# A change to a kernel

A Trainium2 kernel in Tile. Each change is traced through the code before it is run; then its result is given, and at the end why.

## The kernel

This version passes the check below. Parts that the changes do not touch are left out, as marked.

~~~python
from contextlib import ExitStack
import concourse.bass as bass
import concourse.tile as tile
from concourse import mybir
from concourse.bass import ds
from concourse.masks import make_identity
from concourse._compat import with_exitstack
F32 = mybir.dt.float32
I32 = mybir.dt.int32
AF = mybir.ActivationFunctionType
ALU = mybir.AluOpType
AX = mybir.AxisListType
PSUM = bass.MemoryType.PSUM
DRAM = bass.MemoryType.DRAM
P = 128
D = 128
GT = 8
GE = GT * P
W = 128
WG = 512
GL = 4
# ... lines 22 to 28 stand in the diff
    batches = []
    n0 = 0
    while n0 < n_nodes:
        nt = min(NB, (n_nodes - n0) // P)
        rows = P if nt else n_nodes - n0
        nt = max(nt, 1)
        batches.append((n0, rows, nt))
        n0 += rows * nt
    return batches
def last_groups(n_nodes, n_edges):
    ng = -(-n_edges // GE)
    ends = [n0 + rows * nt for n0, rows, nt in batches_of(n_nodes)]
    return [min(ng - 1, -(-(end * n_edges // n_nodes + SLACK) // GE)) for end in ends]
def starts_needed(n_nodes, n_edges):
    ng = -(-n_edges // GE)
    need = [0] * ng
    for (n0, rows, nt), e in zip(batches_of(n_nodes), last_groups(n_nodes, n_edges)):
        for g in range(e + 1, ng):
            need[g] = n0 + rows * nt
    return need
@with_exitstack
def kernel_body(
    ctx: ExitStack,
    tc: tile.TileContext,
    n_edges: int,
    x: bass.AP,
    src_t: bass.AP,
    dst_t: bass.AP,
    ef_t: bass.AP,
    need: bass.AP,
    w_rel_t: bass.AP,
    w_root_t: bass.AP,
    b_rel: bass.AP,
    we1: bass.AP,
    be1: bass.AP,
    we2: bass.AP,
    be2: bass.AP,
    wn1: bass.AP,
    bn1: bass.AP,
    wn2: bass.AP,
    bn2: bass.AP,
    out: bass.AP,
):
    nc = tc.nc
    N = x.shape[0]
    EF = ef_t.shape[0]
    NT = src_t.shape[1]
    NG = NT // GT
    NW = -(-N // WG)
    assert NG <= 512 and N + W <= NW * WG
    batches = batches_of(N)
    ready = last_groups(N, n_edges)
    NBT = len(batches)
    def rows_of(ap, n0, rows, nt):
        return ap[n0 : n0 + rows * nt, :].rearrange("(t p) d -> p t d", p=rows)
    def all_rows(t, rows, nt):
        return t.unsqueeze(1).to_broadcast([P, NB, D])[:rows, :nt, :]
    const = ctx.enter_context(tc.tile_pool(name="const", bufs=1))
    dram = ctx.enter_context(tc.tile_pool(name="dram", bufs=1, space=DRAM))
    def single(shape, name, dtype=F32):
        return const.tile(shape, dtype, name=name)
    h0_d = dram.tile([N, D], F32, name="h0_d")
    h1_d = dram.tile([N, D], F32, name="h1_d")
    agg = single([P, NW * WG], "agg")
    keep = single([P, -(-N // P), D], "keep")
    src_sb = single([P, NT], "src_sb", I32)
    rel = single([P, NG, GT], "rel")
    base_i = single([1, NG], "base_i", I32)
    bad_i = single([1, 1], "bad_i", I32)
    w_root_sb, w_rel_sb = single([D, D], "w_root_sb"), single([D, D], "w_rel_sb")
    we1_sb, we2_sb = single([EF, D], "we1_sb"), single([D, D], "we2_sb")
    wn1_sb, wn2_sb = single([D, D], "wn1_sb"), single([D, D], "wn2_sb")
    be1_sb, bn1_sb = single([D, 1], "be1_sb"), single([D, 1], "bn1_sb")
    be2_sb = single([P, D], "be2_sb")
    b_rel_r, bn2_r = single([1, NB, D], "b_rel_r"), single([1, NB, D], "bn2_r")
    ident, iota = single([P, P], "ident"), single([P, WG], "iota")
    eps, ones_c, ones_r = single([P, 1], "eps"), single([P, 1], "ones_c"), single([1, P], "ones_r")
    with (
        tc.tile_pool(name="fast", bufs=1) as fp,
        tc.tile_pool(name="fast_ps", bufs=1, space=PSUM) as pp,
# ... lines 109 to 142 stand in the diff
            if sem not in sems:
                sems[sem], counts[sem] = tc.alloc_semaphore(f"s_{sem}"), 0
            ins.then_inc(sems[sem], by)
            counts[sem] += by
            return sem, counts[sem]
        def at(engine, *needs):
            best = {}
            for need_ in needs:
                if need_ is not None:
                    best[need_[0]] = max(best.get(need_[0], 0), need_[1])
            for sem, n in best.items():
# ... lines 154 to 201 stand in the diff
            at(V, inc(ins, "dve"))
            for t in range(n):
                ins = V.bn_aggr(mv_[:rows, t, :], st_[:rows, t, :])
            at(A, inc(ins, "dve"))
            ins = A.activation(sd_[:rows, :n], mv_[:rows, :n, 1], AF.Sqrt, bias=eps[:rows])
            return inc(ins, "act")
        def scales(n, rows, mv_, sd_, rs_, nm_, deviations):
            at(V, deviations)
            ins = V.reciprocal(rs_[:rows, :n], sd_[:rows, :n])
            at(V, inc(ins, "dve"))
            ins = V.scalar_tensor_tensor(
                nm_[:rows, :n], mv_[:rows, :n, 0], -1.0, rs_[:rows, :n], op0=ALU.mult, op1=ALU.mult
            )
            return inc(ins, "dve")
        def normalized(h, xr, n, rows, rs_, nm_):
            for t in range(n):
                ins = A.activation(
                    h[:rows, t, :], xr[:rows, t, :], AF.Relu,
# ... lines 220 to 342 stand in the diff
        def node_keep(b):
            n0, rows, nt = batches[b]
            t0 = n0 // P
            at(V, done["h1", b])
            ins = V.tensor_add(keep[:rows, t0 : t0 + nt, :], op[:rows, :nt, :], h1[b % 2][:rows, :nt, :])
            done["keep", b] = inc(ins, "dve")
        def node_hidden(b):
# ... lines 350 to 358 stand in the diff
            t0 = n0 // P
            at(T, done["hid2", b])
            T.matmul(op[:rows, :nt, :], ones_r[:, :rows], bn2_r[:, :nt, :], start=True, stop=False)
            for t in range(nt):
                ins = T.matmul(
                    op[:rows, t, :], hid2[0][:, t * rows : (t + 1) * rows], wn2_sb,
# ... lines 365 to 376 stand in the diff
            ins = S.dma_start(out=dst_i, in_=dst_t.rearrange("p (g t) -> p g t", t=GT))
            done["dst"] = inc(ins, "dst", 16)
            if first < NT:
                ins = S.dma_start(out=src_sb[:, first:], in_=src_t[:, first:])
            done["src", 1] = inc(ins, "src1", 16) if first < NT else done["src", 0]
            done["need"] = inc(S.dma_start(out=need_f, in_=need), "need", 16)
            for t, ap_ in (
                (w_root_sb, w_root_t), (w_rel_sb, w_rel_t), (we1_sb, we1), (we2_sb, we2),
                (wn1_sb, wn1), (wn2_sb, wn2), (be1_sb, be1), (bn1_sb, bn1),
                (be2_sb, be2.to_broadcast([P, D])),
                (b_rel_r, b_rel.unsqueeze(1).to_broadcast([1, NB, D])),
                (bn2_r, bn2.unsqueeze(1).to_broadcast([1, NB, D])),
            ):
                done["const"] = inc(A.dma_start(out=t, in_=ap_), "const", 16)
            ins = G.iota(
                iota, pattern=[[1, WG]], base=0, channel_multiplier=0,
                allow_small_or_imprecise_dtypes=True,
            )
            done["iota"] = inc(ins, "pool")
            at(G, inc(G.memset(ident, 0.0), "pool"))
            ins = G.affine_select(
                out=ident, in_=ident, compare_op=ALU.not_equal, fill=1.0, base=0,
                pattern=[[-1, P]], channel_multiplier=1,
            )
            done["ident"] = inc(ins, "pool")
            V.memset(eps, EPS)
            V.memset(ones_c, 1.0)
            done["ones"] = inc(V.memset(ones_r, 1.0), "dve")
            at(A, done["ones"])
            at(V, done["iota"])
            V.tensor_copy(io, iota[:, :W])
            at(V, done["dst"])
            V.tensor_copy(base_i, dst_i[0:1, :, 0])
            ins = V.tensor_copy(base_f, dst_i[0:1, :, 0])
            at(T, inc(ins, "dve"), done["ones"])
            ins = T.matmul(b4[:, :NG], ones_r, base_f, start=True, stop=True)
            base_ps = inc(ins, "pe")
            at(V, base_ps)
            ins = V.tensor_sub(rel, dst_i, b4[:, :NG].unsqueeze(2).to_broadcast([P, NG, GT]))
            done["rel"] = inc(ins, "dve")
            done["agg"] = inc(V.memset(agg, 0.0), "dve")
            def check_a():
                room = keep.rearrange("p t d -> p (t d)")[:, : NT].rearrange("p (g t) -> p g t", t=GT)
                at(V, done["rel"], done["need"])
                ins = V.tensor_scalar(room, rel, 0.0, None, op0=ALU.is_ge)
                at(V, inc(ins, "dve"))
                ins = V.scalar_tensor_tensor(room, rel, float(W), room, op0=ALU.is_lt, op1=ALU.mult)
                at(V, inc(ins, "dve"))
                V.tensor_reduce(inside_n, room, AX.XY, ALU.add)
                ins = V.tensor_tensor(count, base_f, need_f, ALU.is_lt)
                at(V, inc(ins, "dve"))
                ins = V.tensor_reduce(total[:, 1:2], count, AX.X, ALU.add)
                at(T, inc(ins, "dve"))
                ins = T.matmul(b4[0:1, :1], ones_c, inside_n, start=True, stop=True)
                done["inside"] = inc(ins, "pe")
            def check_b():
                at(V, done["inside"])
                ins = V.tensor_scalar(total[:, 0:1], b4[0:1, :1], -1.0, float(n_edges), op0=ALU.mult, op1=ALU.add)
# ... lines 435 to 497 stand in the diff
        tc.tile_pool(name="slow_ps", bufs=1, space=PSUM) as pp,
    ):
        def norm_relu(xt, rows, nt):
            st = sp.tile([P, NB, 6], F32, name="st")
            mv = sp.tile([P, NB, 2], F32, name="mv")
            for t in range(nt):
                nc.vector.bn_stats(st[:rows, t, :], xt[:rows, t, :])
                nc.vector.bn_aggr(mv[:rows, t, :], st[:rows, t, :])
            sd = sp.tile([P, NB], F32, name="sd")
            nc.scalar.activation(sd[:rows, :nt], mv[:rows, :nt, 1], AF.Sqrt, bias=eps[:rows])
            rs = sp.tile([P, NB], F32, name="rs")
            nc.vector.reciprocal(rs[:rows, :nt], sd[:rows, :nt])
            nm = sp.tile([P, NB], F32, name="nm")
            nc.vector.scalar_tensor_tensor(
                nm[:rows, :nt], mv[:rows, :nt, 0], -1.0, rs[:rows, :nt], op0=ALU.mult, op1=ALU.mult
            )
            h = sp.tile([P, NB, D], F32, name="h")
            for t in range(nt):
                nc.scalar.activation(
                    h[:rows, t, :], xt[:rows, t, :], AF.Relu,
                    bias=nm[:rows, t : t + 1], scale=rs[:rows, t : t + 1],
                )
            return h
        def all_edges(h_d, weighted):
            nc.vector.memset(agg, 0.0)
            with tc.For_i(0, NG, 1) as g:
                idx = sp.tile([P, GT], I32, name="idx")
                nc.sync.dma_start(out=idx, in_=src_t[:, ds(g * GT, GT)])
                to_i = sp.tile([P, GT], I32, name="to_i")
                nc.sync.dma_start(out=to_i, in_=dst_t[:, ds(g * GT, GT)])
                to = sp.tile([P, GT], F32, name="to")
                nc.vector.tensor_copy(to, to_i)
                hs = sp.tile([P, GT, D], F32, name="hs")
                for t in range(GT):
                    nc.gpsimd.indirect_dma_start(
                        out=hs[:, t, :], out_offset=None, in_=h_d,
                        in_offset=bass.IndirectOffsetOnAxis(ap=idx[:, t : t + 1], axis=0),
                    )
                if weighted:
                    ef = sp.tile([EF, GE], F32, name="ef")
                    nc.sync.dma_start(out=ef, in_=ef_t[:, ds(g * GE, GE)])
                    for c in range(0, GT, NB):
                        hp = pp.tile([P, NB * P], F32, name="hp")
                        nc.tensor.matmul(
                            hp, we1_sb, ef[:, c * P : (c + NB) * P], start=True, stop=True
                        )
                        hid = sp.tile([P, NB * P], F32, name="hid")
                        nc.scalar.activation(hid, hp, AF.Silu, bias=be1_sb)
                        wp = pp.tile([P, NB, D], F32, name="wp")
                        for t in range(NB):
                            nc.tensor.matmul(
                                wp[:, t, :], hid[:, t * P : (t + 1) * P], we2_sb,
                                start=True, stop=True,
                            )
                        msg = sp.tile([P, NB, D], F32, name="msg")
                        nc.vector.tensor_add(msg, wp, all_rows(be2_sb, P, NB))
                        nc.vector.tensor_mul(hs[:, c : c + NB, :], msg, hs[:, c : c + NB, :])
                for w in range(NW):
                    off = sp.tile([P, GT], F32, name="off")
                    nc.vector.tensor_scalar_add(off, to, float(-w * WG))
                    oh = sp.tile([P, GT, WG], F32, name="oh")
                    nc.vector.tensor_tensor(
                        oh,
                        iota.unsqueeze(1).to_broadcast([P, GT, WG]),
                        off.unsqueeze(2).to_broadcast([P, GT, WG]),
                        ALU.is_equal,
                    )
                    ap = pp.tile([P, WG], F32, name="ap")
                    for t in range(GT):
                        nc.tensor.matmul(
                            ap, hs[:, t, :], oh[:, t, :], start=(t == 0), stop=(t == GT - 1)
                        )
                    part = agg[:, w * WG : (w + 1) * WG]
                    nc.vector.tensor_add(part, part, ap)
        bad = nc.values_load(bad_i[0:1, 0:1], min_val=0, max_val=NT * P + NG)
        with tc.If(bad > 0):
            for n0, rows, nt in batches:
                xt = sp.tile([P, NB, D], F32, name="xt")
                nc.sync.dma_start(out=xt[:rows, :nt, :], in_=rows_of(x, n0, rows, nt))
                h = norm_relu(xt, rows, nt)
                nc.sync.dma_start(out=rows_of(h0_d, n0, rows, nt), in_=h[:rows, :nt, :])
                tp = pp.tile([P, NB, P], F32, name="tp")
                for t in range(nt):
                    nc.tensor.transpose(tp[:, t, :rows], h[:rows, t, :], ident[:rows, :rows])
                hT = sp.tile([P, NB, P], F32, name="hT")
                nc.scalar.copy(hT[:, :nt, :rows], tp[:, :nt, :rows])
                rp = pp.tile([P, NB, D], F32, name="rp")
                nc.tensor.matmul(
                    rp[:rows, :nt, :], ones_r[:, :rows], b_rel_r[:, :nt, :], start=True, stop=False
                )
                for t in range(nt):
                    nc.tensor.matmul(
                        rp[:rows, t, :], hT[:, t, :rows], w_root_sb, start=False, stop=(t == nt - 1)
                    )
                nc.vector.tensor_add(
                    keep[:rows, n0 // P : n0 // P + nt, :], rp[:rows, :nt, :], xt[:rows, :nt, :]
                )
            all_edges(h0_d, False)
            for n0, rows, nt in batches:
                op = pp.tile([P, NB, D], F32, name="op")
                for t in range(nt):
                    s = n0 + t * rows
                    nc.tensor.matmul(
                        op[:rows, t, :], agg[:, s : s + rows], w_rel_sb, start=True, stop=True
                    )
                kt = keep[:rows, n0 // P : n0 // P + nt, :]
                nc.vector.tensor_add(kt, op[:rows, :nt, :], kt)
                h = norm_relu(keep[:, n0 // P : n0 // P + nt, :], rows, nt)
                nc.sync.dma_start(out=rows_of(h1_d, n0, rows, nt), in_=h[:rows, :nt, :])
                nc.vector.tensor_add(kt, kt, h[:rows, :nt, :])
            all_edges(h1_d, True)
            for n0, rows, nt in batches:
                m = rows * nt
                hp = pp.tile([P, NB * P], F32, name="hp")
                nc.tensor.matmul(hp[:, :m], wn1_sb, agg[:, n0 : n0 + m], start=True, stop=True)
                hid = sp.tile([P, NB * P], F32, name="hid")
                nc.scalar.activation(hid[:, :m], hp[:, :m], AF.Silu, bias=bn1_sb)
                op = pp.tile([P, NB, D], F32, name="op")
                nc.tensor.matmul(
                    op[:rows, :nt, :], ones_r[:, :rows], bn2_r[:, :nt, :], start=True, stop=False
                )
                for t in range(nt):
                    nc.tensor.matmul(
                        op[:rows, t, :], hid[:, t * rows : (t + 1) * rows], wn2_sb,
                        start=False, stop=(t == nt - 1),
                    )
                ot = sp.tile([P, NB, D], F32, name="ot")
                nc.vector.tensor_add(
                    ot[:rows, :nt, :], op[:rows, :nt, :], keep[:rows, n0 // P : n0 // P + nt, :]
                )
                nc.sync.dma_start(out=rows_of(out, n0, rows, nt), in_=ot[:rows, :nt, :])
def kernel(**inputs):
# ... lines 630 to 633 left out
    n_edges = a["src"].shape[0]
    pad = -n_edges % GE
    def by_tile(v, fill):
        return np.pad(v, (0, pad), constant_values=fill).reshape(-1, P).T
    arrays = {
        "x": a["x"],
        "src_t": by_tile(a["src"], 0),
        "dst_t": by_tile(a["dst"], -1),
        "ef_t": np.pad(a["edge_attr_50"].T, ((0, 0), (0, pad))),
        "need": np.array([starts_needed(a["x"].shape[0], n_edges)], np.float32),
        "w_rel_t": a["L0_gnn_W_rel"].T,
        "w_root_t": a["L0_gnn_W_root"].T,
# ... lines 646 to 657 left out
    args = [
        nc.dram_tensor(k, v.shape, mybir.dt.from_np(v.dtype), kind="ExternalInput").ap()
        for k, v in arrays.items()
    ]
    args.append(nc.dram_tensor("out_x", a["x"].shape, F32, kind="ExternalOutput").ap())
    with tile.TileContext(nc) as tc:
        kernel_body(tc, n_edges, *args)
    r = run_bass_kernel_spmd(nc, [arrays], core_ids=[0])
    return r.results[0]["out_x"]
~~~

## The check

Each version is built for the chip and then run in the instruction-level simulator with its race detector on. The run must end, and the outputs must be finite and agree with the reference within bounds. A version can fail by a data race, a semaphore race, a deadlock, NaN or inf, wrong values, a read of memory that it has not written, or a refusal by the build. The simulator fills memory that was never written with NaN and refuses most reads of bytes that still belong to an earlier tile. Tile gives a tile its slot at its first write; tiles of one tag take their slots in the order in which the code first writes them, while other ready work may be reordered; a deadlock over slots is found when the kernel is built.

## Change 1, to the kernel above

~~~diff
--- before.py
+++ after.py
@@ -22,7 +22,8 @@
 NB = 4
 HB = 6
 OB = 3
-EB = 2
+EG = 2
+FG = 16
 SLACK = 3 * GE // 2
 EPS = 1e-5
 def batches_of(n_nodes):
@@ -109,34 +110,34 @@
     ):
         def many(n, shape, name, dtype=F32):
             return [fp.tile(shape, dtype, name=f"{name}{i}") for i in range(n)]
-        dst_i, = many(1, [P, NG, GT], "dst_i", I32)
         base_f, need_f, count = (many(1, [1, NG], n)[0] for n in ("base_f", "need_f", "count"))
         inside_n, = many(1, [P, 1], "inside_n")
         total, = many(1, [1, 2], "total")
         hs = many(HB, [P, GT, D], "hs")
         oh = many(OB, [P, GT, W], "oh")
-        ef = many(EB, [EF, GE], "ef")
-        hid = many(2, [P, NB * P], "hid")
+        ef = many(2, [P, EG * GE], "ef")
+        dst_i = ef[1][:, :NT].bitcast(I32).rearrange("p (g t) -> p g t", t=GT)
+        hid = many(2, [P, GT * P], "hid")
         st, mv = many(2, [P, NB, 6], "st"), many(2, [P, NB, 2], "mv")
         sd, rs, nm = many(2, [P, NB], "sd"), many(2, [P, NB], "rs"), many(2, [P, NB], "nm")
-        stn, = many(1, [P, NB, 6], "stn")
-        mvn, = many(1, [P, NB, 2], "mvn")
-        sdn, rsn, nmn = (many(1, [P, NB], n)[0] for n in ("sdn", "rsn", "nmn"))
+        stn, mvn = many(2, [P, NB, 6], "stn"), many(2, [P, NB, 2], "mvn")
+        sdn, rsn, nmn = (many(2, [P, NB], n) for n in ("sdn", "rsn", "nmn"))
         xt = many(3, [P, NB, D], "xt")
-        h0 = many(1, [P, NB, D], "h0")
-        hT = many(3, [P, NB, P], "hT")
-        h1 = many(2, [P, NB, D], "h1")
+        hT = many(1, [P, NB, P], "hT")
+        h0 = many(3, [P, NB, D], "h0")
+        h1 = h0[:2]
         hid2 = many(1, [P, NB * P], "hid2")
-        ot = many(2, [P, NB, D], "ot")
-        io_b, ap0, ap1, b3, b4, b5, b6, b7 = (
-            pp.tile([P, WG], F32, name=f"bank{i}") for i in range(8)
-        )
+        ot = xt
+        assert NT <= EG * GE
+        io_b, ap0, ap1, b3 = (pp.tile([P, WG], F32, name=f"bank{i}") for i in range(4))
+        hp_b, wp_b = (pp.tile([P, 2 * WG], F32, name=f"pair{i}") for i in range(2))
         io, ap = io_b[:, :W], [ap0[:, :W], ap1[:, :W]]
-        wp = [b.rearrange("p (t d) -> p t d", d=D) for b in (b3, b4)]
-        tp = b3.rearrange("p (t d) -> p t d", d=P)
-        op = b5.rearrange("p (t d) -> p t d", d=D)
-        hp = [b6, b7]
-        AB, WB = len(ap), len(wp)
+        op = b3.rearrange("p (t d) -> p t d", d=D)
+        wp = wp_b.rearrange("p (t d) -> p t d", d=D)
+        tp = wp_b[:, :WG].rearrange("p (t d) -> p t d", d=P)
+        rp = wp_b[:, WG:].rearrange("p (t d) -> p t d", d=D)
+        b4 = hp_b[:, :WG]
+        AB = len(ap)
         V, A, T, G, S = nc.vector, nc.scalar, nc.tensor, nc.gpsimd, nc.sync
         sems, counts, seen, done = {}, {}, {}, {}
         def inc(ins, sem, by=1):
@@ -154,48 +155,34 @@
                 if n > seen.get((engine.engine, sem), 0):
                     seen[engine.engine, sem] = n
                     engine.wait_ge(sems[sem], n)
-        halves = []
-        tiles_of, last = {}, {}
-        for g in range(NG):
-            for c in range(2):
-                n = max(0, min(NB, -(-(n_edges - g * GE) // P) - c * NB))
-                tiles_of[g, c] = n
-                if n:
-                    last[g] = c
-                    halves.append((g, c))
-        place = {k: i for i, k in enumerate(halves)}
+        tiles_of = [min(GT, -(-(n_edges - g * GE) // P)) for g in range(NG)]
         def fetch(layer, g):
-            for t in range(GT):
-                c = t // NB
-                if t - c * NB >= tiles_of[g, c]:
-                    continue
-                if t == 0:
-                    k = layer * NG + g
-                    at(G, done["src", 0 if g < 8 else 1], done.get(("ap", k - HB)))
-                    if layer:
-                        at(G, *(done["h1 out", b] for b in range(max(0, NBT - 2), NBT)))
+            k = layer * NG + g
+            at(G, done["src", 0 if g < 8 else 1], done.get(("ap", k - HB)))
+            if layer:
+                at(G, *(done["h1 out", b] for b in range(max(0, NBT - 2), NBT)))
+            elif g >= FG:
+                at(G, *(done["h0 out", b] for b in range(max(0, NBT - 3), NBT)))
+            for t in range(tiles_of[g]):
                 ins = G.indirect_dma_start(
-                    out=hs[(layer * NG + g) % HB][:, t, :], out_offset=None,
-                    in_=h1_d if layer else x,
+                    out=hs[k % HB][:, t, :], out_offset=None,
+                    in_=h1_d if layer else x if g < FG else h0_d,
                     in_offset=bass.IndirectOffsetOnAxis(
                         ap=src_sb[:, g * GT + t : g * GT + t + 1], axis=0
                     ),
                 )
-                done["hs", layer, g, c] = inc(ins, f"hs{(layer * NG + g) % HB}_{c}", 16)
-        def rows_in(layer, g):
-            return hs[(layer * NG + g) % HB]
+                done["hs", k] = inc(ins, f"hs{k % HB}", 16)
         def compare(layer, g):
-            n = tiles_of[g, 0] + tiles_of[g, 1]
+            n = tiles_of[g]
             k = layer * NG + g
             at(V, done.get(("ap", k - OB)), done["rel"])
-            ins = V.tensor_tensor(
+            return V.tensor_tensor(
                 oh[k % OB][:, :n, :],
                 io.unsqueeze(1).to_broadcast([P, n, W]),
                 rel[:, g, :n].unsqueeze(2).to_broadcast([P, n, W]),
                 ALU.is_equal,
             )
-            done["oh", k] = inc(ins, "dve")
-        def stats(layer, xr, n, rows, st_, mv_, sd_, free):
+        def stats(xr, n, rows, st_, mv_, sd_, free):
             at(V, *free)
             for t in range(n):
                 ins = V.bn_stats(st_[:rows, t, :], xr[:rows, t, :])
@@ -220,123 +207,139 @@
                     bias=nm_[:rows, t : t + 1], scale=rs_[:rows, t : t + 1],
                 )
             return inc(ins, "act")
-        def norm_a(i):
-            g, c = halves[i]
-            xr = rows_in(0, g)[:, c * NB : (c + 1) * NB, :]
-            b = i % 2
-            done["sd", i] = stats(
-                0, xr, tiles_of[g, c], P, st[b], mv[b], sd[b],
-                (done["hs", 0, g, c], done.get(("h", i - 2))),
-            )
-        def norm_b(i):
-            g, c = halves[i]
-            xr = rows_in(0, g)[:, c * NB : (c + 1) * NB, :]
-            b, n = i % 2, tiles_of[g, c]
-            at(A, scales(n, P, mv[b], sd[b], rs[b], nm[b], done["sd", i]))
-            done["h", i] = normalized(xr, xr, n, P, rs[b], nm[b])
+        def norm(g):
+            for c in range(0, tiles_of[g], NB):
+                n = min(NB, tiles_of[g] - c)
+                xr = hs[g % HB][:, c : c + NB, :]
+                b = c // NB
+                dev = stats(xr, n, P, st[b], mv[b], sd[b], (done["hs", g], done.get(("h", b))))
+                at(A, scales(n, P, mv[b], sd[b], rs[b], nm[b], dev))
+                done["h", b] = normalized(xr, xr, n, P, rs[b], nm[b])
+            done["h of", g] = done["h", b]
         def load(g):
-            n = (tiles_of[g, 0] + tiles_of[g, 1]) * P
-            if g >= EB:
-                at(S, done["hp", place[g - EB, last[g - EB]]])
-            ins = S.dma_start(out=ef[g % EB][:, :n], in_=ef_t[:, g * GE : g * GE + n])
-            done["ef", g] = inc(ins, f"ef{g % EB}", 16)
-        def hidden(i):
-            g, c = halves[i]
-            n = tiles_of[g, c] * P
-            at(T, done["ef", g], done.get(("hid", i - 2)), done["const"])
-            ins = T.matmul(
-                hp[i % 2][:, :n], we1_sb, ef[g % EB][:, c * NB * P : c * NB * P + n],
-                start=True, stop=True,
-            )
-            done["hp", i] = inc(ins, "pe")
-            at(A, done["hp", i], done.get(("wp", i - 2)))
-            ins = A.activation(hid[i % 2][:, :n], hp[i % 2][:, :n], AF.Silu, bias=be1_sb)
-            done["hid", i] = inc(ins, "act")
-            if c == last[g] and g + EB < NG:
-                load(g + EB)
-        def weigh(i):
-            g, c = halves[i]
-            n = tiles_of[g, c]
-            at(T, done["hid", i], done.get(("msg", i - WB)), done["hT free"])
+            n = min(EG, NG - g)
+            e = ef[g // EG % 2]
+            at(S, done.get(("hp", g - EG - 1)))
+            ins = S.dma_start(out=e[:EF, : n * GE], in_=ef_t[:, g * GE : (g + n) * GE])
+            done["ef", g // EG] = inc(ins, f"ef{g // EG % 2}", 16)
+        def hidden(g):
+            n = tiles_of[g] * P
+            if g % EG == 0:
+                load(g)
+            at(T, done["ef", g // EG], done.get(("hid", g - 1)), done["const"])
+            e = ef[g // EG % 2][:EF, g % EG * GE : (g % EG + 1) * GE]
+            for c in range(0, n, WG):
+                m = min(WG, n - c)
+                ins = T.matmul(hp_b[:, c : c + m], we1_sb, e[:, c : c + m], start=True, stop=True)
+            done["hp", g] = inc(ins, "pe")
+            at(A, done["hp", g], done.get(("wp", g - 2)))
+            ins = A.activation(hid[g % 2][:, :n], hp_b[:, :n], AF.Silu, bias=be1_sb)
+            done["hid", g] = inc(ins, "act")
+        def weigh(g):
+            n = tiles_of[g]
+            at(T, done["hid", g], done.get(("msg", g - 1)), done["keep", NBT - 1])
             for t in range(n):
                 ins = T.matmul(
-                    wp[i % WB][:, t, :], hid[i % 2][:, t * P : (t + 1) * P], we2_sb,
-                    start=True, stop=True,
-                )
-            done["wp", i] = inc(ins, "pe")
-            w = wp[i % WB][:, :n, :]
-            h = rows_in(1, g)[:, c * NB : c * NB + n, :]
-            at(V, done["wp", i])
-            ins = V.tensor_add(w, w, all_rows(be2_sb, P, n))
-            at(V, inc(ins, "dve"), done["hs", 1, g, c])
-            done["msg", i] = inc(V.tensor_mul(h, w, h), "dve")
-        def scatter(layer, i):
-            g, c = halves[i]
+                    wp[:, t, :], hid[g % 2][:, t * P : (t + 1) * P], we2_sb, start=True, stop=True
+                )
+            done["wp", g] = inc(ins, "pe")
+            compare(1, g)
+            at(V, done["wp", g])
+            w, h = wp[:, :n, :], hs[(NG + g) % HB][:, :n, :]
+            ins = V.tensor_add(w, w, be2_sb.unsqueeze(1).to_broadcast([P, n, D]))
+            at(V, inc(ins, "dve"), done["hs", NG + g])
+            done["msg", g] = inc(V.tensor_mul(h, w, h), "dve")
+        def scatter(layer, g):
             k = layer * NG + g
-            at(T, done["msg", i] if layer else done["h", i], done["oh", k], done.get(("add", k - AB)))
-            for t in range(tiles_of[g, c]):
+            if layer:
+                at(T, done["msg", g])
+            else:
+                at(T, done["h of", g] if g < FG else done["hs", k], done["oh", k])
+            at(T, done.get(("add", k - AB)))
+            for t in range(tiles_of[g]):
                 ins = T.matmul(
-                    ap[k % AB], rows_in(layer, g)[:, c * NB + t, :], oh[k % OB][:, c * NB + t, :],
-                    start=(c == 0 and t == 0), stop=(c == last[g] and t == tiles_of[g, c] - 1),
-                )
-            if c == last[g]:
-                done["ap", k] = inc(ins, "pe")
+                    ap[k % AB], hs[k % HB][:, t, :], oh[k % OB][:, t, :],
+                    start=(t == 0), stop=(t == tiles_of[g] - 1),
+                )
+            done["ap", k] = inc(ins, "pe")
         firsts = {}
         def add(layer, g):
             k = layer * NG + g
             if g % GL == 0:
-                _, firsts[k // 1] = nc.values_load_multi_w_load_instructions(
+                _, firsts[k] = nc.values_load_multi_w_load_instructions(
                     base_i[0:1, g : min(g + GL, NG)],
                     engines=[mybir.EngineType.DVE], min_val=0, max_val=N - 1,
                 )
             at(V, done["ap", k], done.get(("add", k - 1)), done["agg"])
             window = agg[:, ds(firsts[k - g % GL][g % GL], W)]
             done["add", k] = inc(V.tensor_add(window, window, ap[k % AB]), "dve")
+            return done["add", k]
         def node_load(b):
             n0, rows, nt = batches[b]
-            at(S, done.get(("x1", b - 3)))
+            at(S, done.get(("kept", b - 3)))
             ins = S.dma_start(out=xt[b % 3][:rows, :nt, :], in_=rows_of(x, n0, rows, nt))
             done["xt", b] = inc(ins, f"xt{b % 3}", 16)
         def node_root(b):
             n0, rows, nt = batches[b]
-            xr = xt[b % 3]
-            dev = stats(0, xr, nt, rows, stn, mvn, sdn, (done["xt", b], done.get("nodes act")))
-            at(A, scales(nt, rows, mvn, sdn, rsn, nmn, dev), done.get(("tp", b - 1)))
-            at(T, normalized(h0[0], xr, nt, rows, rsn, nmn), done.get(("hT", b - 1)), done["ident"])
+            t0 = n0 // P
+            xr, h = xt[b % 3], h0[b % 3]
+            dev = stats(xr, nt, rows, stn[0], mvn[0], sdn[0], (done["xt", b], done.get("h0")))
+            at(A, scales(nt, rows, mvn[0], sdn[0], rsn[0], nmn[0], dev))
+            at(A, done.get(("h0 out", b - 3)), done.get(("tp", b - 3)))
+            done["h0"] = normalized(h, xr, nt, rows, rsn[0], nmn[0])
+            at(S, done["h0"])
+            ins = S.dma_start(out=rows_of(h0_d, n0, rows, nt), in_=h[:rows, :nt, :])
+            done["h0 out", b] = inc(ins, f"h0out{b % 3}", 16)
+            at(T, done["h0"], done.get(("hT", b - 1)), done["ident"])
             for t in range(nt):
-                ins = T.transpose(tp[:, t, :rows], h0[0][:rows, t, :], ident[:rows, :rows])
+                ins = T.transpose(tp[:, t, :rows], h[:rows, t, :], ident[:rows, :rows])
             done["tp", b] = inc(ins, "pe")
-            at(A, done["tp", b], done.get(("op", b - 3)))
-            done["hT", b] = inc(A.copy(hT[b % 3][:, :nt, :rows], tp[:, :nt, :rows]), "act")
-            done["nodes act"] = done["hT", b]
+        def node_root_b(b):
+            n0, rows, nt = batches[b]
+            t0 = n0 // P
+            at(A, done["tp", b], done.get(("rp", b - 1)))
+            done["hT", b] = inc(A.copy(hT[0][:, :nt, :rows], tp[:, :nt, :rows]), "act")
+            at(T, done["hT", b], done.get(("kept", b - 1)), done["const"], done["ones"], done["checked"])
+            T.matmul(
+                rp[:rows, :nt, :], ones_r[:, :rows], b_rel_r[:, :nt, :], start=True, stop=False
+            )
+            for t in range(nt):
+                ins = T.matmul(
+                    rp[:rows, t, :], hT[0][:, t, :rows], w_root_sb, start=False, stop=(t == nt - 1)
+                )
+            done["rp", b] = inc(ins, "pe")
+        def node_root_c(b):
+            n0, rows, nt = batches[b]
+            t0 = n0 // P
+            at(V, done["rp", b])
+            ins = V.tensor_add(
+                keep[:rows, t0 : t0 + nt, :], rp[:rows, :nt, :], xt[b % 3][:rows, :nt, :]
+            )
+            done["kept", b] = inc(ins, "dve")
         def node_sum(b):
             n0, rows, nt = batches[b]
-            at(T, done["hT", b], done["add", ready[b]], done.get(("keep", b - 1)), done["const"], done["ones"])
-            T.matmul(
-                op[:rows, :nt, :], ones_r[:, :rows], b_rel_r[:, :nt, :], start=True, stop=False
-            )
+            t0 = n0 // P
+            at(T, done["add", ready[b]], done.get(("keep", b - 1)), done["const"])
             for t in range(nt):
                 s = n0 + t * rows
-                T.matmul(op[:rows, t, :], agg[:, s : s + rows], w_rel_sb, start=False, stop=False)
-                ins = T.matmul(
-                    op[:rows, t, :], hT[b % 3][:, t, :rows], w_root_sb, start=False, stop=(t == nt - 1)
-                )
+                ins = T.matmul(op[:rows, t, :], agg[:, s : s + rows], w_rel_sb, start=True, stop=True)
             done["op", b] = inc(ins, "pe")
-            at(V, done["op", b])
+            at(V, done["op", b], done["kept", b])
             o = op[:rows, :nt, :]
-            ins = V.tensor_add(o, o, xt[b % 3][:rows, :nt, :])
-            done["x1", b] = inc(ins, "dve")
+            ins = V.tensor_add(o, o, keep[:rows, t0 : t0 + nt, :])
             done["dev", b] = stats(
-                0, op, nt, rows, stn, mvn, sdn, (done["x1", b], done.get("nodes act"))
+                op, nt, rows, stn[1], mvn[1], sdn[1], (inc(ins, "dve"), done.get(("h1", b - 1)))
             )
             ins = V.memset(agg[:, n0 : n0 + rows * nt], 0.0)
             done["agg"] = inc(ins, "dve")
         def node_norm(b):
             n0, rows, nt = batches[b]
-            at(A, scales(nt, rows, mvn, sdn, rsn, nmn, done["dev", b]), done.get(("h1 out", b - 2)),
-               done.get(("keep", b - 2)))
-            done["h1", b] = normalized(h1[b % 2], op, nt, rows, rsn, nmn)
-            done["nodes act"] = done["h1", b]
+            at(A, scales(nt, rows, mvn[1], sdn[1], rsn[1], nmn[1], done["dev", b]))
+            if b < 2:
+                at(A, *(done["h0 out", b] for b in range(max(0, NBT - 3), NBT)))
+            else:
+                at(A, done["h1 out", b - 2], done["keep", b - 2])
+            done["h1", b] = normalized(h1[b % 2], op, nt, rows, rsn[1], nmn[1])
             at(S, done["h1", b])
             ins = S.dma_start(out=rows_of(h1_d, n0, rows, nt), in_=h1[b % 2][:rows, :nt, :])
             done["h1 out", b] = inc(ins, f"h1out{b % 2}", 16)
@@ -350,9 +353,9 @@
             n0, rows, nt = batches[b]
             m = rows * nt
             at(T, done["add", NG + ready[b]], done.get(("ot", b - 1)), done["keep", NBT - 1])
-            ins = T.matmul(b5[:, :m], wn1_sb, agg[:, n0 : n0 + m], start=True, stop=True)
+            ins = T.matmul(b3[:, :m], wn1_sb, agg[:, n0 : n0 + m], start=True, stop=True)
             at(A, inc(ins, "pe"), done.get(("out mm", b - 1)))
-            ins = A.activation(hid2[0][:, :m], b5[:, :m], AF.Silu, bias=bn1_sb)
+            ins = A.activation(hid2[0][:, :m], b3[:, :m], AF.Silu, bias=bn1_sb)
             done["hid2", b] = inc(ins, "act")
         def node_out(b):
             n0, rows, nt = batches[b]
@@ -365,12 +368,12 @@
                     start=False, stop=(t == nt - 1),
                 )
             done["out mm", b] = inc(ins, "pe")
-            at(V, done["out mm", b], done.get(("out", b - 2)))
-            o = ot[b % 2][:rows, :nt, :]
+            at(V, done["out mm", b], done.get(("out", b - 3)))
+            o = ot[b % 3][:rows, :nt, :]
             ins = V.tensor_add(o, op[:rows, :nt, :], keep[:rows, t0 : t0 + nt, :])
             done["ot", b] = inc(ins, "dve")
             at(S, done["ot", b])
-            done["out", b] = inc(S.dma_start(out=rows_of(out, n0, rows, nt), in_=o), f"out{b % 2}", 16)
+            done["out", b] = inc(S.dma_start(out=rows_of(out, n0, rows, nt), in_=o), f"out{b % 3}", 16)
         with tc.tile_critical():
             first = min(8, NG) * GT
             done["src", 0] = inc(S.dma_start(out=src_sb[:, :first], in_=src_t[:, :first]), "src0", 16)
@@ -435,63 +438,59 @@
                 at(V, inc(ins, "dve"))
                 ins = V.tensor_add(total[:, 0:1], total[:, 0:1], total[:, 1:2])
                 at(V, inc(ins, "dve"))
-                done["hT free"] = inc(V.tensor_copy(bad_i, total[:, 0:1]), "dve")
+                done["checked"] = inc(V.tensor_copy(bad_i, total[:, 0:1]), "dve")
             beside = {0: {}, 1: {}}
-            def plan(layer, i, what):
-                beside[layer].setdefault(min(max(i, 0), len(halves)), []).append(what)
-            plan(0, 4, check_a)
-            plan(0, 6, check_b)
-            before = len(halves)
-            roots = []
-            for b in reversed(range(NBT)):
-                before = min(2 * ready[b] - 4, before - 4)
-                roots.append((b, before))
-            for b, i in reversed(roots):
-                plan(0, i - 6, lambda b=b: node_load(b))
-                plan(0, i, lambda b=b: node_root(b))
+            def plan(layer, g, what):
+                beside[layer].setdefault(min(max(g, 0), NG), []).append(what)
+            plan(0, 0, check_a)
+            plan(0, 0, check_b)
             for b in range(NBT):
-                i = place.get((ready[b] + 1, 0), len(halves)) + 1
-                plan(0, i, lambda b=b: node_sum(b))
-                plan(0, i + 1, lambda b=b: node_norm(b))
-                plan(0, i + 2, lambda b=b: node_keep(b))
-                plan(1, i, lambda b=b: node_hidden(b))
-                plan(1, i + 1, lambda b=b: node_out(b))
+                plan(0, b // 2, lambda b=b: node_root(b))
+                plan(0, b // 2, lambda b=b: node_root_b(b))
+                plan(0, b // 2, lambda b=b: node_root_c(b))
+                plan(0, b // 2, lambda b=b: node_load(b + 3) if b + 3 < NBT else None)
+            for b in range(NBT):
+                for layer, parts in ((0, (node_sum, node_norm, node_keep)), (1, (node_hidden, node_out))):
+                    for j, part in enumerate(parts):
+                        plan(layer, ready[b] + 2 + j, lambda b=b, part=part: part(b))
+            for b in range(min(3, NBT)):
+                node_load(b)
             for layer in range(2):
-                k = layer * NG
-                for g in range(min(HB, NG)):
-                    fetch(layer, g)
-                for g in range(min(OB - 1, NG)):
-                    compare(layer, g)
-                if layer:
-                    for i in range(min(3, len(halves))):
-                        hidden(i)
-                        if i < 2:
-                            weigh(i)
-                for i, (g, c) in enumerate(halves):
+                fetch(layer, 0)
+                if not layer:
+                    done["oh", 0] = inc(compare(0, 0), "dve")
+                else:
+                    for g in range(min(2, NG)):
+                        hidden(g)
+                    weigh(0)
+                for g in range(NG):
+                    k = layer * NG + g
+                    if g + 1 < NG:
+                        fetch(layer, g + 1)
                     if not layer:
-                        norm_a(i)
-                    if c == 0 and g + OB - 1 < NG:
-                        compare(layer, g + OB - 1)
-                    if c == (0 if not layer else last[g]) and g:
-                        add(layer, g - 1)
-                    if not layer:
-                        norm_b(i)
-                    elif i + 3 < len(halves):
-                        hidden(i + 3)
-                    scatter(layer, i)
-                    if layer and i + 2 < len(halves):
-                        weigh(i + 2)
-                    if c == last[g] and g + HB < NG:
-                        fetch(layer, g + HB)
-                    for what in beside[layer].get(i, ()):
+                        if g + 1 < NG:
+                            ins = compare(0, g + 1)
+                        if g:
+                            done["oh", k + 1] = add(0, g - 1)
+                        elif g + 1 < NG:
+                            done["oh", k + 1] = inc(ins, "dve")
+                        if g < FG:
+                            norm(g)
+                        scatter(0, g)
+                    else:
+                        if g:
+                            add(1, g - 1)
+                        if g + 2 < NG:
+                            hidden(g + 2)
+                        scatter(1, g)
+                        if g + 1 < NG:
+                            weigh(g + 1)
+                    for what in beside[layer].get(g, ()):
                         what()
-                    if not layer and i == len(halves) - 8:
-                        for g_ in range(min(EB, NG)):
-                            load(g_)
                 add(layer, NG - 1)
-                for what in beside[layer].get(len(halves), ()):
+                for what in beside[layer].get(NG, ()):
                     what()
-            for b in range(max(0, NBT - 2), NBT):
+            for b in range(max(0, NBT - 3), NBT):
                 at(S, done["out", b])
     with (
         tc.tile_pool(name="slow", bufs=1) as sp,
~~~

### Trace

1. The hunks in order.
 - Constants: `EB` goes; `EG = 2` and `FG = 16` come.
 - Buffers: `dst_i` becomes a view of `ef[1]`, `h1 = h0[:2]`, `ot = xt`, `hT` drops to one, `h0` grows to three. PSUM becomes four single banks and two pairs; `tp`, `rp` and `wp` share one pair, `b4` and `hp_b` the other.
 - Edge work goes by group instead of by half. The `hs` semaphores go from two per slot to one, and `compare` loses its own increment.
 - Groups from 16 on gather normalized rows from `h0_d`. Node work writes `h0_d` and puts the root term in `keep`.
 - `node_hidden`/`node_out`: `b3`, and three output slots.
 - The plan and the main loop are rewritten.

2. Space. PSUM is 4 banks + 2 × 2 banks = 8, the exact capacity. In SBUF per partition, `ef` goes from 2 × 4 KiB to 2 × 8 KiB and `hid` from 4 to 8 KiB, so +12 KiB. `hT` gives back 4, `h1` 4, `ot` 4 and `dst_i` NT × 4 bytes, while `h0` takes 4. Net growth is about 4 KiB less NT × 4 bytes, plus small statistics tiles. N and NT are not printed, so the total cannot be formed. The growth is small or negative.

3. Operand legality. `hp_b[:, c : c + m]` with `c` 0 or 512 keeps each matmul in one bank, and `wp[:, t, :]` is 128 columns, four per bank. The Silu reads 1024 columns over two banks; the Trainium skill's page of advanced details says trn2 reads several PSUM banks in one instruction. `tensor_add(w, w, be2...)` has one PSUM input and an fp32 PSUM output. `e` starts at partition 0, like `we1_sb`. All are legal.

4. Is `dst_i` overwritten early? Its readers are the two base copies and `tensor_sub(rel, dst_i, ...)`, all on Vector. `ef[1]` is first loaded by `load(2)`, called from `hidden(2)` in trip 0 of layer 1. `done.get(("hp", -1))` is None, so that load has no direct wait. Sync's queue has already waited for `done["h1", b]`, an ACT count behind Vector scales issued after `rel`. That chain closes it. Later, `load(4)` waits `hp 1`, the last reader of `ef[0]`, and `load(6)` waits `hp 3`.

5. `hs` semaphores. Up to eight gathers add 8 × 16 = 128 to `hs{k % 6}`, and the recorded count is the total, so no wait is for a partial value. The next fetch into the slot waits `("ap", k - 6)`. That matmul waited for normalization or `msg`, and those for the earlier gathers. For g ≥ 16, `done["hs", k]` is waited by Tensor itself. No other increments can meet a wait.

6. `oh` without its own increment. Before the loop `compare(0,0)` increments into `done["oh",0]`, and in trip 0 `compare(0,1)` into `done["oh",1]`. Trip 1: `compare(0,2)`, then `done["oh", 2] = add(0,0)`. The add is later on Vector, a strict FIFO by the PSUM page of the Trainium skill, and it retires after the compare. In the last trip there is no compare, and key NG is written but never read, because layer 1 waits `msg`, issued after `compare(1,g)`. Reuse of `oh` waits `ap k-3`, emitted earlier: `compare(0,g+1)` needs `ap g-2`.

7. `norm`. For c = 0 and 4, b = 0 and 1. `stats` waits `("h", b)`, the ACT use of that statistics set in the previous group. `"h of"` is the last half's count, and ACT is FIFO, so it covers both halves.

8. `tp`/`rp`/`wp`. Transposes of batch b wait `hT b-1`, so ACT has left bank 0 of the pair. `rp` matmuls wait `kept b-1`, so Vector has left bank 1. Single `hT` waits `rp b-1`. Layer 1's first `wp` waits `done["keep", NBT - 1]`, after every `kept`, and each `kept` follows `rp`, which follows the ACT copy. Thereafter `msg g-1`. No bank is shared by two engines at once.

9. `b4` in `hp_b`. `check_b` reads it on Vector; Tensor waits `done["checked"]` in `node_root_b`, before any `hidden`. Then each `hidden` waits `hid g-1`. `hid[g % 2]` waits `wp g-2`: `hidden(g+2)` in trip g needs `wp g`, emitted in trip g-1.

10. `h1` over `h0`. `node_norm(0)` and `(1)` wait the last three `h0 out`, covering all three slots, since each earlier store of a slot was waited by `done.get(("h0 out", b - 3))`. The transposes that read those slots were waited by ACT through `tp`. These keys must exist: roots are emitted in trip b // 2, `node_norm(0)` in trip `ready[0] + 3`. With 16 edges a node, `ready[0]` = ceil(9728 / 1024) = 10, so trip 13, enough for 28 batches. `fetch(0,16)` runs at the top of trip 15 and needs roots by trip 14, hence 30 batches. N is not printed; at about 10000 nodes there are about 21 batches. It closes for such sizes but cannot be closed exactly.

11. Does `fetch` read `h0_d` before it is stored? `elif g >= FG` waits the last three stores, whose slot chain covers the earlier ones. All N rows are written by the batches.

12. `keep` as scratch. `check_a` uses `keep` as `room` in trip 0, ahead of the roots in the same list. `check_b` waits for `inside`, after the reduction of `room`, so `kept` writes follow. Later `node_sum` waits `done["kept", b]` before reading.

13. `xt` as `ot`. Layer 1's writes are on Vector, after `kept`. ACT's reads of `xt` came before the transposes, hence before `kept`. Slot reuse waits `("out", b - 3)`, and the end waits for three stores. `node_load(b + 3)` is emitted after `node_root_c(b)` and waits `kept b`.

14. Does `node_sum(b+1)` ever precede `node_keep(b)`, so that `done.get(("keep", b))` is silently None? Keep lies at `ready[b] + 4`, the next sum at `ready[b+1] + 2`, so a gap of two groups suffices, since the list order is by b. Full batches at 16 edges a node are 8 groups apart. Short batches come last, where `SLACK` pushes `ready` toward NG-1 and everything clamps to NG in batch order. `node_hidden(b+1)` needs a gap of one. It closes for such density.

15. Deadlock. Every wait names a count already issued in program order, and each queue follows that order, so no cycle forms. Sync's `load` and output stores obey this too.

16. Arithmetic. The sum is bias + root + x in `keep`, then agg × W_rel added; only the association differs. `rp` starts once over its columns, then accumulates. `op` uses start and stop per disjoint tile. The `agg` memset comes after `op` and before layer 1's adds.

17. Weighing: no fault is met on the printed lines. The riskiest access is `h1` written into `h0` slots, closed by the three `h0 out` waits and ACT's `tp` waits. What remains is the dependence on unseen N and edge count in steps 2, 10 and 14. The forecast is that it passes.

Verdict before the run: it passes the check (chance of passing: 80 in 100).

### Result

The version passed the check.

## Why change 1 passed

A near version failed with a data race:

~~~text
RaceCondition: Single-core race (core 0)
READ(xt0_128) without proper synchronization with prior op WRITE(xt0_128) that updates s_xt0 to 32, but this READ only waited on s_xt0 >= 16. The prior op is SDMA packets on HWDGE queue of SP (qSPDynamicHW) engines 0,1,2,3,4,5,6,7,8,9,10,11,12,13,14,15 (#8 on engine 0).
Prior Instruction I-331 :  SP DMACopy out=[dt.float32@xt0_128_set:[[512, 128], [128, 4], [1, 128]]] in=[dt.float32@in_x_set+196608:[[128, 128], [16384, 4], [1, 128]]] queue=qSPDynamicHW mode=Copy oob_is_err=True cce_op=AluOpType.bypass single_packet=False ant_dge_precooked=True  update:S[s_xt0]+=16
[cut]
~~~

From that version to this one:

~~~diff
--- before.py
+++ after.py
@@ -447,7 +447,7 @@
             for b in range(NBT):
                 plan(0, b // 2, lambda b=b: node_root(b))
-                plan(0, b // 2, lambda b=b: node_load(b + 3) if b + 3 < NBT else None)
                 plan(0, b // 2, lambda b=b: node_root_b(b))
                 plan(0, b // 2, lambda b=b: node_root_c(b))
+                plan(0, b // 2, lambda b=b: node_load(b + 3) if b + 3 < NBT else None)
             for b in range(NBT):
                 for layer, parts in ((0, (node_sum, node_norm, node_keep)), (1, (node_hidden, node_out))):
~~~

The riskiest spot is the reuse of `xt[b % 3]`. `node_root_c(b)` now reads `xt[b % 3]` last, and `node_load(b + 3)` overwrites that slot. The load's only guard is `at(S, done.get(("kept", b - 3)))`, and `at` skips a None. So the wait exists only if `node_root_c(b)` is emitted before `node_load(b + 3)`. The passing code plans the load right after `node_root_c(b)` in the `beside` list of trip `b // 2`, and the main loop runs that list in order.

The near version planned the load right after `node_root`. At that moment `("kept", 0)` was not in `done`, so Sync issued the load of batch 3 with no such wait. The message fits: the source offset 196608 is 1536 × 128, row 1536, the fourth batch of 512 rows, and this second load raises `s_xt0` to 32. Vector had waited only for 16, in `stats`. The reader is cut; it is likely the `tensor_add` of `node_root_c(0)`, which would mix batch 3's rows into batch 0's residual. The rule that decides is the code's own: `done.get` gives a wait only for work already emitted. The message confirms it.

The other reuses close as well: `h1` over `h0` waits the last three `h0 out`, and `dst_i` is read before `ef[1]` is first loaded.

On a chip. No chip run of this version is shown, and a pass in the simulator leaves that open.

The trace in hindsight. Step 13 decided it: "`node_load(b + 3)` is emitted after `node_root_c(b)` and waits `kept b`" is exactly the order the near version lacked. Step 17 ranked another reuse as riskiest, yet its closing lines are right.



Steps 2, 10 and 14 depended on node and edge counts that are not printed. The pass settles, for the tested input, that the space fits, that the `h0 out` keys exist when read, and that each `keep` is emitted in time. Other sizes are not run.

To carry over. When a buffer's last reader moves to a later helper and the refill's wait is looked up with `done.get`, check that the plan emits that reader before the refill; otherwise the wait silently vanishes.
